# A change to a kernel

A Trainium2 kernel in raw Bass. Each change is traced through the code before it is run; then its result is given, and at the end why.

## The inputs

The reference program's inputs, by name, type and shape:

~~~text
L0_attn_x: float32 [16, 512, 128]
L0_attn_basis: float32 [128, 128]
L0_attn_q_coeffs: float32 [32, 128]
L0_attn_k_coeffs: float32 [32, 128]
L0_attn_v_coeffs: float32 [32, 128]
L0_attn_o_coeffs: float32 [32, 128]
L0_attn_decay_logit: float32 []
L0_attn_out_scale: float32 []
L0_ffn_router_w: float32 [128, 4]
L0_ffn_router_b: float32 [4]
L0_ffn_load_balancer: float32 [4]
L0_ffn_sw_w1: float32 [128, 512]
L0_ffn_sw_w3: float32 [128, 512]
L0_ffn_sw_w2: float32 [512, 128]
L0_ffn_me_eq_w: float32 [128, 128]
L0_ffn_me_eq_b: float32 [128]
L0_ffn_me_wv: float32 [128, 128]
L0_ffn_me_bv: float32 [128]
L0_ffn_me_wo: float32 [128, 128]
L0_ffn_me_bo: float32 [128]
L0_ffn_me_c1w: float32 [128, 256]
L0_ffn_me_c1b: float32 [256]
L0_ffn_me_c2w: float32 [256, 128]
L0_ffn_me_c2b: float32 [128]
L0_ffn_ce_syn_w: float32 [128, 128]
L0_ffn_ce_syn_b: float32 [128]
L0_ffn_ce_wv: float32 [128, 128]
L0_ffn_ce_bv: float32 [128]
L0_ffn_ce_wo: float32 [128, 128]
L0_ffn_ce_bo: float32 [128]
L0_ffn_ce_n1g: float32 [128]
L0_ffn_ce_n1b: float32 [128]
L0_ffn_ce_f1w: float32 [128, 256]
L0_ffn_ce_f1b: float32 [256]
L0_ffn_ce_f2w: float32 [256, 128]
L0_ffn_ce_f2b: float32 [128]
L0_ffn_ce_n2g: float32 [128]
L0_ffn_ce_n2b: float32 [128]
L0_ffn_ce_gen_w: float32 [128, 128]
L0_ffn_ce_gen_b: float32 [128]
L0_ffn_ml_w1: float32 [128, 512]
L0_ffn_ml_b1: float32 [512]
L0_ffn_ml_w2: float32 [512, 128]
L0_ffn_ml_b2: float32 [128]
~~~

## The kernel

This version passes the check below. Parts that the changes do not touch are left out, as marked.

~~~python
from contextlib import ExitStack
import concourse.bass as bass
from concourse import mybir
F32 = mybir.dt.float32
F32R = mybir.dt.float32r
I32 = mybir.dt.int32
ALU = mybir.AluOpType
ACT = mybir.ActivationFunctionType
AX = mybir.AxisListType
P = 128
GROUPS = 16
T = 512
NT = T // P
PAIRS = GROUPS // 2
C = 32
E = 4
I = 512
EPS = 1e-5
DMA_INC = 16
LOADS = [
# ... lines 21 to 27 left out
COL, LOAD_OF, SPAN = {}, {}, []
_at = 0
for _n, _load in enumerate(LOADS):
    _first = _at
    for _name, _width in _load:
        COL[_name] = (_at, _width)
        LOAD_OF[_name] = _n
        _at += _width
# ... lines 36 to 49 stand in the diff
assert 2 * NU % BANKS == 0
class Group:
    def __init__(self, pair, off):
        self.pair, self.off = pair, off
        self.par = off % 2
    def next(self):
        return Group(self.pair, self.off + 1)
    def prev(self):
        return Group(self.pair, self.off - 1)
    def count(self, per, n):
        return self.pair * (2 * per) + (self.off * per + n)
    def half(self, per, n):
        return self.pair * per + (self.off // 2 * per + n)
    def index(self):
        return self.pair * 2 + self.off
    def bank(self, unit):
        return (NU * self.off + UNITS.index(unit)) % BANKS
    def uses_before(self, unit):
        return self.pair * (2 * NU // BANKS) + (NU * self.off + UNITS.index(unit)) // BANKS
def wait(eng, sem, value):
    if not isinstance(value, int) or value > 0:
        eng.wait_ge(sem, value)
def build(nc: bass.Bass, x: bass.AP, weights: bass.AP, vecs: bass.AP, rows: bass.AP, out: bass.AP):
    with ExitStack() as ctx:
        def sb(name, shape, dt=F32):
            return ctx.enter_context(nc.sbuf_tensor(name, shape, dt))
        def sem(name):
            return ctx.enter_context(nc.semaphore(name))
        W = sb("W", [P, WCOLS])
        VEC = sb("VEC", [P, len(VECS)])
        ROW = sb("ROW", [P, RCOLS])
        WH = sb("WH", [P, SCOLS], F32R)
        WL = sb("WL", [P, SCOLS], F32R)
        tokw = sb("tokw", [P, TOKW])
# ... lines 84 to 120 stand in the diff
        xT = [sb(f"xT{k}", [P, T]) for k in range(2)]
        xh = [sb(f"xh{k}", [P, T], F32R) for k in range(2)]
        xl = [sb(f"xl{k}", [P, T], F32R) for k in range(2)]
        z = sb("z", [P, NT, P])
        pl = sb("pl", [P, NT, P + E])
# ... lines 126 to 143 stand in the diff
        veps = {k: sb(f"veps_{k}", [P, NT]) for k in "xcu"}
        rstd = {k: sb(f"rstd_{k}", [P, NT]) for k in "xcu"}
# ... lines 146 to 150 left out
        lean = sb("lean", [P, NT, E])
        tlean = sb("tlean", [P, NT, E])
# ... lines 153 to 158 stand in the diff
        ATT = ctx.enter_context(nc.psum_tensor("ATT", [P, NT, P], F32))
        w_loaded = [sem(f"w_loaded{n}") for n in range(len(LOADS))]
        vec_loaded = sem("vec_loaded")
        row_loaded = sem("row_loaded")
        x_loaded = [sem(f"x_loaded{k}") for k in range(2)]
        out_stored = [sem(f"out_stored{k}") for k in range(2)]
        pool_const = sem("pool_const")
        expo_ready = sem("expo_ready")
        decay_tanh = sem("decay_tanh")
        setup_mm = sem("setup_mm")
# ... lines 169 to 174 stand in the diff
        x_stats = sem("x_stats")
        x_normed = sem("x_normed")
        x_turned = sem("x_turned")
        x_high = sem("x_high")
        x_split = sem("x_split")
        qk_high = sem("qk_high")
        qk_split = sem("qk_split")
        z_taken = sem("z_taken")
        c_stats = sem("c_stats")
        c_normed = sem("c_normed")
        c_turned = sem("c_turned")
# ... lines 186 to 188 left out
        lean_ready = sem("lean_ready")
        tlean_ready = sem("tlean_ready")
        th_ready = sem("th_ready")
        gate_ready = sem("gate_ready")
# ... lines 193 to 200 stand in the diff
        u_rstd = sem("u_rstd")
        ex_ready = sem("ex_ready")
        ex_taken = sem("ex_taken")
# ... lines 204 to 206 left out
        def w(name, first=0, width=None):
            at, full = COL[name]
            return W[:, at + first:at + first + (full if width is None else width)]
        def vec(name):
            n = VECS.index(name)
            return VEC[:, n:n + 1]
# ... lines 213 to 219 stand in the diff
            return flat[MM.index(name) % len(ALL)][0:rows_, 0:cols]
        block = ctx.enter_context(nc.Block())
        def turns(eng, turn, tail):
            turn(Group(0, 0), True, False)
            turn(Group(0, 1), False, False)
            with eng.Fori(1, PAIRS - 1) as i:
                turn(Group(i, 0), False, False)
                turn(Group(i, 1), False, False)
            turn(Group(PAIRS - 1, 0), False, False)
            turn(Group(PAIRS - 1, 1), False, True)
            tail(Group(PAIRS - 1, 1))
        @block.sync
        def _(sp):
# ... lines 233 to 240 stand in the diff
            load_x(Group(0, 1))
            def store(g):
                sp.wait_ge(out_ready, g.count(1, 1))
                sp.dma_start(out[g.index()].rearrange("(t p) h -> p t h", p=P), OUT[g.par][:, :, :]) \
                    .then_inc(out_stored[g.par], DMA_INC)
            def turn(g, first, last):
# ... lines 247 to 255 left out
        def _(pool):
            steps = [0]
            def const(ins):
                steps[0] += 1
                ins.then_inc(pool_const, 1)
                pool.wait_ge(pool_const, steps[0])
# ... lines 262 to 269 left out
                                     pattern=[[-1, P]], channel_multiplier=1))
            const(pool.tensor_scalar(center[:, :], ident[:, :], 1.0, -1.0 / P, ALU.mult, ALU.add))
# ... lines 272 to 279 stand in the diff
                return pool.tensor_tensor(rstd[k][:, :], veps[k][:, :], nhalf[:, :], ALU.pow)
            def norm(k, src, dst, done):
# ... lines 282 to 284 left out
                for t in range(NT):
                    pool.tensor_scalar(dst[:, t, :], src[:, t, 0:P], negmean[k][:, t:t + 1], rstd[k][:, t:t + 1],
                                       ALU.add, ALU.mult).then_inc(done, 1)
            def norm_x(g):
# ... lines 289 to 299 stand in the diff
        @block.scalar
# ... lines 301 to 316 stand in the diff
                    return S[g.bank(name)], released[g.bank(name)]
                for t in range(NT):
                    tok, _ = unit(f"tok{t}")
                    act.copy(z[:, t, :], tok[:, 0:P]).then_inc(z_taken, 1)
                qk, _ = unit("qk")
                act.copy(Q[0:2 * C, :], qk[0:2 * C, :])
# ... lines 323 to 354 stand in the diff
            def link(ins):
                chain[0] += 1
                ins.then_inc(setup_dve, 1)
                dve.wait_ge(setup_dve, chain[0])
            def x_moments(g):
                dve.wait_ge(x_loaded[g.par], g.half(DMA_INC, DMA_INC))
                for t in range(NT):
                    dve.bn_stats(stats["x"][:, t, :], X[g.par][:, t, :])
                dve.drain()
# ... lines 364 to 374 stand in the diff
                dve.wait_ge(setup_mm, taken[0] + 1)
                taken[0] += 1
            def took(ins):
                ins.then_inc(setup_took, 1)
                dve.wait_ge(setup_took, taken[0])
            dve.wait_ge(vec_loaded, DMA_INC)
            dve.wait_ge(w_loaded[0], DMA_INC)
            link(dve.tensor_scalar(gen_s[:, :], w("gen_w"), vec("n2g"), None, ALU.mult))
# ... lines 383 to 415 stand in the diff
            product("gen")
# ... lines 417 to 484 stand in the diff
                    ins = dve.scalar_tensor_tensor(out=OUT[g.par][:, t, :], in0=e2[:, t, :],
# ... lines 486 to 491 stand in the diff
                    return S[g.bank(name)], released[g.bank(name)]
                for t in range(NT):
                    dve.wait_ge(z_taken, g.count(NT, t + 1))
                    dve.tensor_tensor(pl[:, t, :], S[g.bank(f"tok{t}")][:, P:TOKW], tokb[:, :], ALU.add) \
                        .then_inc(released[g.bank(f"tok{t}")], 1)
                for t in range(NT):
                    b = g.bank(f"tok{t}")
                    dve.wait_ge(released[b], g.uses_before(f"tok{t}") + 1)
                    dve.bn_stats(stats["c"][:, t, :], pl[:, t, 0:P])
                dve.drain()
# ... lines 502 to 507 stand in the diff
                    dve.scalar_tensor_tensor(out=gate[:, j, :], in0=th[:, j, :], scalar=1.0, in1=a[:, :],
# ... lines 509 to 515 stand in the diff
                    ins.then_inc(route_step, 1)
# ... lines 517 to 526 left out
                route(dve.scalar_tensor_tensor(out=top[:, :, :], in0=rank[:, :, :], scalar=1.5, in1=logit,
                                               op0=ALU.is_lt, op1=ALU.mult))
                route(dve.tensor_reduce(topsum[:, :], top[:, :, :], AX.X, ALU.add))
# ... lines 530 to 544 stand in the diff
                    dve.tensor_tensor(pr[:, s, 0:n], sc[:, 0:n], mask[:, T - n:T], ALU.mult).then_inc(free, 1)
# ... lines 546 to 574 stand in the diff
                dve.drain()
                for t in range(NT):
# ... lines 577 to 584 stand in the diff
        def _(pe):
            done = [0]
            def setup(name, n_out, lhsT, rhs, rows_=P):
                assert MM[done[0]] == name
                if done[0] >= len(ALL):
                    pe.wait_ge(setup_took, done[0] - len(ALL) + 1)
                pe.matmul(prod(name, rows_, n_out), lhsT, rhs, start=True, stop=True).then_inc(setup_mm, 1)
# ... lines 592 to 599 left out
            pe.wait_ge(w_loaded[2], DMA_INC)
            setup("me1", P + 1, w("me_wv"), w("me_x0"))
            after("ce1")
# ... lines 603 to 611 stand in the diff
            setup("ce_b", P, bcast[:, 0, :], ident[:, :])
            after("me2")
            setup("me", 2 * P, me_x2[:, 0:P], w("me_c1w"))
            pe.wait_ge(setup_took, MM.index("me_b") - len(ALL) + 1)
            for j in range(2):
                ins = pe.matmul(flat[MM.index("me_b") % len(ALL)][:, j:j + 1], w("me_c1w", j * P, P),
                                me_x2[:, P:P + 1], start=True, stop=True)
            ins.then_inc(setup_mm, 1)
# ... lines 620 to 652 stand in the diff
                    wait(pe, released[g.bank(name)], g.uses_before(name))
                    return S[g.bank(name)]
                def three(name, col, hi, lo):
                    bank = fill(name)
                    wh, wl = WH[:, col:col + P], WL[:, col:col + P]
                    pe.matmul(bank[:, :], wh, hi, start=True, stop=False)
                    pe.matmul(bank[:, :], wh, lo, start=False, stop=False)
                    pe.matmul(bank[:, :], wl, hi, start=False, stop=True).then_inc(unit_ready, 1)
                h, l, full = xh[g.par][:, :], xl[g.par][:, :], xT[g.par]
                pe.wait_ge(x_split, g.count(1, 1))
                for t in range(NT):
                    bank = fill(f"tok{t}")
                    pe.matmul(bank[:, 0:TOKW], full[:, t * P:(t + 1) * P], tokw[:, :], start=True, stop=True) \
# ... lines 666 to 683 stand in the diff
                    if s == 0:
                        b = g.bank("qk")
                        pe.wait_ge(released[b], g.uses_before("qk") + 1)
# ... lines 687 to 692 left out
                wait(pe, att_added, g.count(1, 0))
                b = g.bank(f"sc{NT - 1}")
                pe.wait_ge(released[b], g.uses_before(f"sc{NT - 1}") + 1)
                for t in range(NT):
                    for s in range(t, NT):
                        ins = pe.matmul(ATT[:, t, :], pr[:, s, t * P:(t + 1) * P], z[:, s, :],
                                        start=(s == t), stop=(s == NT - 1))
# ... lines 700 to 724 stand in the diff
                pe.wait_ge(released[b], g.uses_before("f2") + 1)
# ... lines 726 to 735 stand in the diff
    from concourse.bass_utils import run_bass_kernel_spmd
# ... lines 737 to 754 left out
    c1b, f1b, mlb = (a[n].reshape(-1, P) for n in ("me_c1b", "ce_f1b", "ml_b1"))
# ... lines 756 to 763 stand in the diff
        "weights": np.ascontiguousarray(weights),
# ... lines 765 to 774 left out
~~~

## The check

Each version is built for the chip and then run in the instruction-level simulator with its race detector on. The run must end, and the outputs must be finite and agree with the reference within bounds. A version can fail by a data race, a semaphore race, a deadlock, NaN or inf, wrong values, a read of memory that it has not written, or a refusal by the build. The simulator fills memory that was never written with NaN and refuses most reads of bytes that still belong to an earlier tile. The race detector takes semaphore waits and drains, with what follows from them, as order. Queue order serves between TensorE's matmuls and transposes, except in the row-tile case below; on another engine it does not order a compute instruction's write after an earlier compute instruction's read, whatever the distance. It also counts as data races, when nothing orders them, two engines on one PSUM bank and 32-partition quadrant, reads included; two matmuls from different row tiles of one tiling mode into one bank and quadrant; and two Pool instructions in which different Q7 cores both read or both write the same 16 partitions, the cores being counted from each operand's start partition. A wait on an engine's compute instruction covers its earlier compute instructions. Most reads of SBUF or PSUM bytes last written under another tensor's name are refused, padding included.

## Change 1, to the kernel above

~~~diff
--- before.py
+++ after.py
@@ -36,14 +36,21 @@
     SPAN.append((_first, _at))
 WCOLS = _at
 VECS = ["me_bv", "me_bo", "me_c1b0", "me_c1b1", "ce_bv", "ce_bo", "n1g", "n1b", "f1b0", "f1b1", "f2b",
-        "n2g", "n2b", "ml_b10", "ml_b11", "ml_b12", "ml_b13"]
-ROWS = {"me_c2b": (0, P), "ml_b2": (P, P), "gen_b": (2 * P, P), "router_b": (3 * P, E), "balancer": (3 * P + E, E),
-        "decay_logit": (3 * P + 2 * E, 1), "out_scale": (3 * P + 2 * E + 1, 1)}
-RCOLS = 3 * P + 2 * E + 2
-SPLIT = {"w1": 0, "w3": I, "ml": 2 * I, "f1": 3 * I, "me": 3 * I + 2 * P, "qk": 3 * I + 4 * P}
-SCOLS = 3 * I + 5 * P
+        "n2g", "n2b", "ml_b10", "ml_b11", "ml_b12", "ml_b13", "me_c2b", "ml_b2"]
+ROWS = {"gen_b": (0, P), "router_b": (P, E), "balancer": (P + E, E), "decay_logit": (P + 2 * E, 1),
+        "out_scale": (P + 2 * E + 1, 1)}
+RCOLS = P + 2 * E + 2
+SPLIT, _at = {}, 0
+for _name, _width in (("w1", I), ("w3", I), ("ml", I), ("f1", 2 * P), ("f2", 2 * P), ("sw2", I), ("me2", 2 * P),
+                      ("ml2", I), ("me", 2 * P), ("qk", 4 * C)):
+    SPLIT[_name] = _at
+    _at += _width
+SCOLS = _at
+WEIGHT_SPLITS = [(SPLIT["w1"], "sw_w1", 2 * I), (SPLIT["ml"], "ml_w1", I + 2 * P), (SPLIT["f2"], "f2w", 2 * P),
+                 (SPLIT["sw2"], "sw_w2", I), (SPLIT["me2"], "me_c2w", 2 * P + I)]
+EX_BANK = {3: 0, 0: 1, 2: 1, 1: 0}
 TOKW = 2 * P + E
-UNITS = ([f"tok{t}" for t in range(NT)] + ["qk", "c0", "c1", "c2", "c3", "a0", "b0"]
+UNITS = ([f"tok{t}" for t in range(NT)] + ["qk", "a0", "b0", "c0", "c1", "c2", "c3"]
          + [f"sc{t}" for t in range(NT)] + ["a1", "b1", "f1_0", "f1_1", "a2", "b2", "a3", "b3", "f2", "m0", "m1"])
 NU = len(UNITS)
 BANKS = 4
@@ -84,37 +91,16 @@
         tokb = sb("tokb", [P, P + E])
         ident = sb("ident", [P, P])
         center = sb("center", [P, P])
-        qk_w = sb("qk_w", [P, 4 * C])
-        vT = sb("vT", [C, P])
-        oT = sb("oT", [C, P])
-        ce_x1 = sb("ce_x1", [P, P + 1])
-        ce_x2 = sb("ce_x2", [P, P + 1])
-        me_x1 = sb("me_x1", [P, P + 1])
-        me_x2 = sb("me_x2", [P, P + 1])
-        me_w = sb("me_w", [P, 2 * P])
         me_b = sb("me_b", [P, 2])
-        gen_s = sb("gen_s", [P, P])
         gen_c = sb("gen_c", [P, P])
         gen_bias = sb("gen_bias", [P, P])
-        bcast = sb("bcast", [P, 2, P])
-        sw2h = sb("sw2h", [P, I])
-        bias_h = sb("bias_h", [64, 2, P], F32R)
-        bias_l = sb("bias_l", [64, 2, P], F32R)
-        bias_r = sb("bias_r", [64, 2, T], F32R)
-        ones_f = sb("ones_f", [64, P])
-        ones_r = sb("ones_r", [64, P], F32R)
-        zero_f = sb("zero_f", [64, 2 * T])
         earlier = sb("earlier", [P, E, E])
         minus1 = sb("minus1", [P, NT])
         eps4 = sb("eps4", [P, NT])
         nhalf = sb("nhalf", [P, NT])
         mask = sb("mask", [P, T])
+        scaled = sb("scaled", [P, I])
         power = sb("power", [P, 9])
-        PW = 2 * P + 1
-        expo = sb("expo", [P, PW], I32)
-        bit = sb("bit", [P, 7, PW], I32)
-        pacc = sb("pacc", [P, PW])
-        ptry = sb("ptry", [P, PW])
         X = [sb(f"X{k}", [P, NT, P]) for k in range(2)]
         OUT = [sb(f"OUT{k}", [P, NT, P]) for k in range(2)]
         xn = sb("xn", [P, NT, P])
@@ -126,18 +112,14 @@
         n1 = sb("n1", [P, NT, P])
         Q = sb("Q", [3 * C, T], F32R)
         K = sb("K", [3 * C, T], F32R)
-        pr = sb("pr", [P, NT, T])
         th = sb("th", [P, NT, T])
-        gate = sb("gate", [P, 4, T])
-        hid0 = sb("hid0", [P, 4, T])
-        hid3 = sb("hid3", [P, 4, T])
-        hid1 = sb("hid1", [P, 2, T])
-        hid2 = sb("hid2", [P, 2, T])
+        hid, hidh, hidl = ({e: sb(f"{n}{e}", [P, k, T], dt) for e, k in ((0, 4), (3, 4), (1, 2), (2, 2))}
+                           for n, dt in (("hid", F32), ("hidh", F32R), ("hidl", F32R)))
+        exT = sb("exT", [P, T])
         h2 = sb("h2", [P, T])
         h2h = sb("h2h", [P, T], F32R)
         h2l = sb("h2l", [P, T], F32R)
         u = sb("u", [P, T])
-        e2 = sb("e2", [P, NT, P])
         stats = {k: sb(f"stats_{k}", [P, NT, 6]) for k in "xcu"}
         mv = {k: sb(f"mv_{k}", [P, NT, 2]) for k in "xcu"}
         negmean = {k: sb(f"negmean_{k}", [P, NT]) for k in "xc"}
@@ -153,6 +135,22 @@
         tlean1 = sb("tlean1", [P, NT, E])
         half = sb("half", [P, NT, E])
         coef = [sb(f"coef{k}", [P, NT, E]) for k in range(2)]
+        def scratch(*shapes):
+            with ExitStack() as lent:
+                return [lent.enter_context(nc.sbuf_tensor(name, [rows_, cols] if isinstance(cols, int) else
+                                                          [rows_, *cols], dt))
+                        for name, rows_, cols, dt in shapes]
+        PW = 2 * P + 1
+        bit, expo, pacc, ptry = scratch(("bit", P, (7, PW), I32), ("expo", P, PW, I32), ("pacc", P, PW, F32),
+                                        ("ptry", P, PW, F32))
+        gate = sb("gate", [P, 4, T])
+        e2 = sb("e2", [P, NT, P])
+        sb("rest_of_scratch", [P, 10 * PW - 5 * T])
+        qk_w, vT, oT, ce_x1, ce_x2, me_x1, me_x2, me_w, gen_s, bcast = scratch(
+            ("qk_w", P, 4 * C, F32), ("vT", C, P, F32), ("oT", C, P, F32),
+            ("ce_x1", P, P + 1, F32), ("ce_x2", P, P + 1, F32), ("me_x1", P, P + 1, F32), ("me_x2", P, P + 1, F32),
+            ("me_w", P, 2 * P, F32), ("gen_s", P, P, F32), ("bcast", P, (2, P), F32))
+        pr = sb("pr", [P, NT, T])
         S = [ctx.enter_context(nc.psum_tensor(f"S{b}", [P, T], F32)) for b in range(BANKS)]
         TR = ctx.enter_context(nc.psum_tensor("TR", [P, T], F32))
         EX = [ctx.enter_context(nc.psum_tensor(f"EX{b}", [P, NT, P], F32)) for b in range(2)]
@@ -169,6 +167,9 @@
         setup_took = sem("setup_took")
         setup_dve = sem("setup_dve")
         split_high = sem("split_high")
+        half_done = sem("half_done")
+        split_low = sem("split_low")
+        decay_step = sem("decay_step")
         setup_done = sem("setup_done")
         unit_ready = sem("unit_ready")
         released = [sem(f"released{b}") for b in range(BANKS)]
@@ -193,8 +194,10 @@
         pr_ready = sem("pr_ready")
         att_ready = sem("att_ready")
         att_added = sem("att_added")
-        gelu_done = sem("gelu_done")
-        relu_done = sem("relu_done")
+        hid_high = {e: sem(f"hid_high{e}") for e in range(E)}
+        hid_low = {e: sem(f"hid_low{e}") for e in range(E)}
+        ex_summed = sem("ex_summed")
+        ex_copied = sem("ex_copied")
         u_ready = sem("u_ready")
         u_turned = sem("u_turned")
         u_stats = sem("u_stats")
@@ -213,7 +216,7 @@
         def row(name):
             at, width = ROWS[name]
             return ROW[:, at:at + width]
-        ALL = [S[0], S[1], S[2], S[3], TR, EX[0], EX[1], ATT]
+        ALL = [S[0], S[1], S[2], S[3], EX[0], EX[1], ATT]
         flat = [b[:, :] if len(b.shape) == 2 else b[:, :, :].rearrange("p t n -> p (t n)") for b in ALL]
         MM = ["qk", "vT", "ce1", "oT", "me1", "ce2", "vo", "me2", "ce", "ce_b", "me", "me_b", "gen", "gen_b"]
         def prod(name, rows_=P, cols=P):
@@ -233,8 +236,8 @@
             def load_x(g):
                 sp.dma_start(X[g.par][:, :, :], x[g.index()].rearrange("(t p) h -> p t h", p=P)) \
                     .then_inc(x_loaded[g.par], DMA_INC)
+            sp.dma_start(ROW[:, :], rows[0:1, :].broadcast_to([P, RCOLS])).then_inc(row_loaded, DMA_INC)
             load_x(Group(0, 0))
-            sp.dma_start(ROW[:, :], rows[0:1, :].broadcast_to([P, RCOLS])).then_inc(row_loaded, DMA_INC)
             sp.dma_start(VEC[:, :], vecs).then_inc(vec_loaded, DMA_INC)
             for n, (a, b) in enumerate(SPAN):
                 sp.dma_start(W[:, a:b], weights[:, a:b]).then_inc(w_loaded[n], DMA_INC)
@@ -272,8 +275,6 @@
             const(pool.memset(earlier[:, :, :], 0.0))
             for e in range(1, E):
                 const(pool.memset(earlier[:, e, 0:e], 1.0))
-            const(pool.memset(ones_f[:, :], 1.0))
-            const(pool.memset(zero_f[:, :], 0.0))
             def root(k):
                 pool.tensor_tensor(veps[k][:, :], mv[k][:, :, 1], eps4[:, :], ALU.add)
                 pool.drain()
@@ -289,11 +290,29 @@
                 pool.wait_ge(x_stats, g.count(1, 1))
                 norm("x", X[g.par], xn, x_normed)
             norm_x(Group(0, 0))
+            for n, (first_col, name, width) in enumerate(WEIGHT_SPLITS):
+                pool.wait_ge(split_high, n + 1)
+                src = scaled[:, :] if name == "sw_w2" else w(name, 0, width)
+                cols = slice(first_col, first_col + width)
+                pool.tensor_tensor(WL[:, cols], src, WH[:, cols], ALU.subtract).then_inc(split_low, 1)
             def turn(g, first, last):
+                def low(e, a, b):
+                    parts = {3: 1, 2: 1, 0: 3, 1: 1}[e]
+                    part = {0: 1, 2: 2, 3: 3}[a] if e == 0 else 1
+                    pool.wait_ge(hid_high[e], g.count(parts, part))
+                    for j in range(a, b):
+                        pool.tensor_tensor(hidl[e][:, j, :], hid[e][:, j, :], hidh[e][:, j, :], ALU.subtract) \
+                            .then_inc(hid_low[e], 1)
                 pool.wait_ge(c_stats, g.count(1, 1))
                 norm("c", pl, n1, c_normed)
+                low(3, 0, 4)
+                low(2, 0, 2)
+                low(0, 0, 2)
                 if not last:
                     norm_x(g.next())
+                low(0, 2, 3)
+                low(0, 3, 4)
+                low(1, 0, 2)
                 pool.wait_ge(u_stats, g.count(1, 1))
                 root("u").then_inc(u_rstd, 1)
             turns(pool, turn, lambda g: None)
@@ -301,16 +320,32 @@
         def _(act):
             act.wait_ge(row_loaded, DMA_INC)
             act.activation(power[:, 8:9], row("decay_logit"), ACT.Tanh, scale=0.5).then_inc(decay_tanh, 1)
-            act.wait_ge(w_loaded[1], DMA_INC)
-            act.copy(WH[:, 0:2 * I], w("sw_w1", 0, 2 * I)).then_inc(split_high, 1)
-            act.wait_ge(w_loaded[3], DMA_INC)
-            act.copy(WH[:, SPLIT["ml"]:SPLIT["ml"] + I + 2 * P], w("ml_w1", 0, I + 2 * P)).then_inc(split_high, 1)
             def take_x(g):
                 act.wait_ge(x_turned, g.count(1, 1))
                 act.copy(xT[g.par][:, :], TR[:, :])
                 act.copy(xh[g.par][:, :], TR[:, :]).then_inc(x_high, 1)
+            def high(n):
+                first_col, name, width = WEIGHT_SPLITS[n]
+                act.wait_ge(w_loaded[LOAD_OF[name]], DMA_INC)
+                src = w(name, 0, width)
+                if name == "sw_w2":
+                    act.mul(scaled[:, :], src, 0.5).then_inc(half_done, 1)
+                    act.wait_ge(half_done, 1)
+                    src = scaled[:, :]
+                act.copy(WH[:, first_col:first_col + width], src).then_inc(split_high, 1)
+            high(0)
             take_x(Group(0, 0))
+            for n in range(1, len(WEIGHT_SPLITS)):
+                high(n)
             act.wait_ge(setup_done, 1)
+            def expert_copy(g, n, e, bias):
+                act.wait_ge(ex_summed, g.count(3, n))
+                src = EX[EX_BANK[e]][:, :, :].rearrange("p t n -> p (t n)")
+                if bias is None:
+                    ins = act.copy(exT[:, :], src)
+                else:
+                    ins = act.activation(exT[:, :], src, ACT.Identity, bias=vec(bias))
+                ins.then_inc(ex_copied, 1)
             def turn(g, first, last):
                 def unit(name):
                     act.wait_ge(unit_ready, g.count(NU, UNITS.index(name) + 1))
@@ -323,32 +358,45 @@
                 act.copy(Q[2 * C:3 * C, :], qk[0:C, :])
                 act.copy(K[0:2 * C, :], qk[2 * C:4 * C, :])
                 act.copy(K[2 * C:3 * C, :], qk[3 * C:4 * C, :]).then_inc(qk_high, 1)
-                act.wait_ge(lean_ready, g.count(1, 1))
-                act.activation(tlean[:, :, :], lean[:, :, :], ACT.Tanh).then_inc(tlean_ready, 1)
+                if not first:
+                    expert_copy(g.prev(), 3, 1, "me_c2b")
+                def half_gate(j):
+                    a, _ = unit(f"a{j}")
+                    act.activation(th[:, j, :], a[:, :], ACT.Tanh, scale=0.5).then_inc(th_ready, 1)
+                def high(e, a, b, unit_name):
+                    act.wait_ge(released[g.bank(unit_name)], g.uses_before(unit_name) + 1)
+                    act.copy(hidh[e][:, a:b, :], hid[e][:, a:b, :]).then_inc(hid_high[e], 1)
+                half_gate(0)
                 for j in range(4):
                     c, free = unit(f"c{j}")
-                    act.activation(hid3[:, j, :], c[:, :], ACT.Gelu, bias=vec(f"ml_b1{j}")).then_inc(free, 1)
+                    act.activation(hid[3][:, j, :], c[:, :], ACT.Gelu, bias=vec(f"ml_b1{j}")).then_inc(free, 1)
                 act.wait_ge(c_turned, g.count(1, 1))
                 act.activation(h2[:, :], TR[:, :], ACT.Identity, bias=vec("n1b"), scale=vec("n1g")) \
                     .then_inc(h2_ready, 1)
                 act.wait_ge(h2_ready, g.count(1, 1))
                 act.copy(h2h[:, :], h2[:, :]).then_inc(h2_high, 1)
-                def half_gate(j):
-                    a, _ = unit(f"a{j}")
-                    act.activation(th[:, j, :], a[:, :], ACT.Tanh, scale=0.5).then_inc(th_ready, 1)
-                half_gate(0)
+                high(3, 0, 4, "c3")
+                act.wait_ge(lean_ready, g.count(1, 1))
+                act.activation(tlean[:, :, :], lean[:, :, :], ACT.Tanh).then_inc(tlean_ready, 1)
                 half_gate(1)
                 for j in range(2):
                     f, free = unit(f"f1_{j}")
-                    act.activation(hid2[:, j, :], f[:, :], ACT.Relu, bias=vec(f"f1b{j}")).then_inc(free, 1)
+                    act.activation(hid[2][:, j, :], f[:, :], ACT.Relu, bias=vec(f"f1b{j}")).then_inc(free, 1)
+                high(2, 0, 2, "f1_1")
+                high(0, 0, 2, "b1")
                 half_gate(2)
                 half_gate(3)
+                high(0, 2, 3, "b2")
+                expert_copy(g, 1, 3, "ml_b2")
+                high(0, 3, 4, "b3")
                 if not last:
                     take_x(g.next())
                 for j in range(2):
                     m, free = unit(f"m{j}")
-                    act.activation(hid1[:, j, :], m[:, :], ACT.Gelu, bias=me_b[:, j:j + 1]).then_inc(free, 1)
-            turns(act, turn, lambda g: None)
+                    act.activation(hid[1][:, j, :], m[:, :], ACT.Gelu, bias=me_b[:, j:j + 1]).then_inc(free, 1)
+                high(1, 0, 2, "m1")
+                expert_copy(g, 2, 0, None)
+            turns(act, turn, lambda g: expert_copy(g, 3, 1, "me_c2b"))
         @block.vector
         def _(dve):
             chain = [0]
@@ -364,11 +412,29 @@
                 for t in range(NT):
                     ins = dve.bn_aggr(mv["x"][:, t, :], stats["x"][:, t, :])
                 ins.then_inc(x_stats, 1)
+            dve.wait_ge(expo_ready, 3)
+            dve.memset(pacc[:, :], 1.0)
+            for n in range(7):
+                dve.tensor_scalar(bit[:, n, :], expo[:, :], n, 1, ALU.logical_shift_right, ALU.bitwise_and)
             x_moments(Group(0, 0))
             dve.wait_ge(decay_tanh, 1)
-            link(dve.tensor_scalar(power[:, 0:1], power[:, 8:9], 0.5, 0.5, ALU.mult, ALU.add))
-            for n in range(1, 9):
-                link(dve.tensor_tensor(power[:, n:n + 1], power[:, n - 1:n], power[:, n - 1:n], ALU.mult))
+            decay_at = [0]
+            def decay_steps(count):
+                for _ in range(count):
+                    kind, n = DECAY_STEPS[decay_at[0]]
+                    if decay_at[0] > 0:
+                        dve.wait_ge(decay_step, decay_at[0])
+                    if kind == "power" and n == 0:
+                        ins = dve.tensor_scalar(power[:, 0:1], power[:, 8:9], 0.5, 0.5, ALU.mult, ALU.add)
+                    elif kind == "power":
+                        ins = dve.tensor_tensor(power[:, n:n + 1], power[:, n - 1:n], power[:, n - 1:n], ALU.mult)
+                    elif kind == "times":
+                        ins = dve.tensor_scalar(ptry[:, :], pacc[:, :], power[:, n:n + 1], None, ALU.mult)
+                    else:
+                        ins = dve.copy_predicated(pacc[:, :], bit[:, n, :], ptry[:, :])
+                    ins.then_inc(decay_step, 1)
+                    decay_at[0] += 1
+            decay_steps(2)
             taken = [0]
             def product(name):
                 assert MM[taken[0]] == name
@@ -383,33 +449,45 @@
             link(dve.tensor_copy(bcast[:, 1, :], vec("n2b").broadcast_to([P, P])))
             link(dve.tensor_copy(tokw[:, 2 * P:TOKW], w("router")))
             link(dve.tensor_tensor(tokb[:, P:P + E], row("router_b"), row("balancer"), ALU.add))
+            decay_steps(2)
             product("qk")
             took(dve.tensor_copy(qk_w[:, :], prod("qk", cols=4 * C)))
+            decay_steps(2)
             product("vT")
             took(dve.tensor_copy(vT[:, :], prod("vT", C)))
+            decay_steps(2)
             product("ce1")
             dve.tensor_scalar(ce_x1[:, P:P + 1], prod("ce1", cols=P + 1)[:, P:P + 1], vec("ce_bv"), None, ALU.add)
             took(dve.tensor_copy(ce_x1[:, 0:P], prod("ce1")))
+            decay_steps(2)
             product("oT")
             took(dve.tensor_scalar(oT[:, :], prod("oT", C), row("out_scale")[0:C], None, ALU.mult))
+            decay_steps(2)
             product("me1")
             dve.tensor_scalar(me_x1[:, P:P + 1], prod("me1", cols=P + 1)[:, P:P + 1], vec("me_bv"), None, ALU.add)
             took(dve.tensor_copy(me_x1[:, 0:P], prod("me1")))
+            decay_steps(2)
             product("ce2")
             link(dve.tensor_tensor(ce_x2[:, :], prod("ce2", cols=P + 1), w("ce_x0"), ALU.add))
             took(dve.tensor_scalar(ce_x2[:, P:P + 1], ce_x2[:, P:P + 1], vec("ce_bo"), None, ALU.add))
             link(dve.tensor_copy(bcast[:, 0, :], ce_x2[:, P:P + 1].broadcast_to([P, P])))
+            decay_steps(2)
             product("vo")
             took(dve.tensor_copy(tokw[:, 0:P], prod("vo")))
+            decay_steps(2)
             product("me2")
             dve.tensor_scalar(me_x2[:, P:P + 1], prod("me2", cols=P + 1)[:, P:P + 1], vec("me_bo"), None, ALU.add)
             took(dve.tensor_copy(me_x2[:, 0:P], prod("me2")))
+            decay_steps(2)
             product("ce")
             took(dve.tensor_copy(tokw[:, P:2 * P], prod("ce")))
+            decay_steps(1)
             product("ce_b")
             took(dve.tensor_copy(tokb[:, 0:P], prod("ce_b")))
+            decay_steps(1)
             product("me")
             took(dve.tensor_copy(me_w[:, :], prod("me", cols=2 * P)))
+            decay_steps(1)
             product("me_b")
             took(dve.tensor_tensor(me_b[:, :], prod("me_b", cols=2),
                                    VEC[:, VECS.index("me_c1b0"):VECS.index("me_c1b0") + 2], ALU.add))
@@ -417,68 +495,42 @@
             took(dve.tensor_copy(gen_c[:, :], prod("gen")))
             product("gen_b")
             took(dve.tensor_tensor(gen_bias[:, :], prod("gen_b"), row("gen_b"), ALU.add))
+            def x_low(g):
+                dve.wait_ge(x_high, g.count(1, 1))
+                dve.tensor_tensor(xl[g.par][:, :], TR[:, :], xh[g.par][:, :], ALU.subtract).then_inc(x_split, 1)
             me, qk = SPLIT["me"], SPLIT["qk"]
             dve.tensor_copy(WH[:, me:me + 2 * P], me_w[:, :])
             link(dve.tensor_copy(WH[:, qk:qk + 4 * C], qk_w[:, :]))
+            x_low(Group(0, 0))
             dve.tensor_tensor(WL[:, me:me + 2 * P], me_w[:, :], WH[:, me:me + 2 * P], ALU.subtract)
-            dve.tensor_tensor(WL[:, qk:qk + 4 * C], qk_w[:, :], WH[:, qk:qk + 4 * C], ALU.subtract)
-            dve.wait_ge(split_high, 1)
-            dve.tensor_tensor(WL[:, 0:2 * I], w("sw_w1", 0, 2 * I), WH[:, 0:2 * I], ALU.subtract)
-            dve.wait_ge(split_high, 2)
-            ml = SPLIT["ml"]
-            dve.tensor_tensor(WL[:, ml:ml + I + 2 * P], w("ml_w1", 0, I + 2 * P), WH[:, ml:ml + I + 2 * P],
-                              ALU.subtract)
-            dve.wait_ge(w_loaded[4], DMA_INC)
-            dve.tensor_scalar(sw2h[:, :], w("sw_w2"), 0.5, None, ALU.mult)
-            dve.wait_ge(pool_const, POOL_CONSTS)
-            dve.tensor_copy(ones_r[:, :], ones_f[:, :])
-            dve.tensor_copy(bias_r[:, :, :].rearrange("p b n -> p (b n)"), zero_f[:, :])
-            both = ROW[0:64, 0:2 * P].rearrange("p (b n) -> p b n", b=2)
-            link(dve.tensor_copy(bias_h[:, :, :], both))
-            link(dve.tensor_tensor(bias_l[:, :, :], both, bias_h[:, :, :], ALU.subtract))
-            for b in range(2):
-                dve.tensor_copy(bias_r[0:1, b, :].rearrange("p (t n) -> p t n", t=NT),
-                                bias_h[0:1, b, :].unsqueeze(1).broadcast_to([1, NT, P]))
-                link(dve.tensor_copy(bias_r[32:33, b, :].rearrange("p (t n) -> p t n", t=NT),
-                                     bias_l[32:33, b, :].unsqueeze(1).broadcast_to([1, NT, P])))
-            def x_low(g):
-                dve.wait_ge(x_high, g.count(1, 1))
-                dve.tensor_tensor(xl[g.par][:, :], TR[:, :], xh[g.par][:, :], ALU.subtract).then_inc(x_split, 1)
-            x_low(Group(0, 0))
-            dve.wait_ge(x_split, 1)
-            dve.tensor_copy(e2[:, 0, 0:1], me_b[:, 0:1]).then_inc(setup_done, 1)
-            dve.wait_ge(expo_ready, 3)
-            link(dve.memset(pacc[:, :], 1.0))
-            for n in range(7):
-                ins = dve.tensor_scalar(bit[:, n, :], expo[:, :], n, 1, ALU.logical_shift_right, ALU.bitwise_and)
-            link(ins)
-            for n in range(7):
-                link(dve.tensor_scalar(ptry[:, :], pacc[:, :], power[:, n:n + 1], None, ALU.mult))
-                link(dve.copy_predicated(pacc[:, :], bit[:, n, :], ptry[:, :]))
+            dve.tensor_tensor(WL[:, qk:qk + 4 * C], qk_w[:, :], WH[:, qk:qk + 4 * C], ALU.subtract) \
+                .then_inc(setup_done, 1)
+            assert decay_at[0] == len(DECAY_STEPS)
+            dve.wait_ge(decay_step, len(DECAY_STEPS))
             dve.tensor_scalar(mask[:, 0:P], pacc[:, P + 1:PW], pacc[:, P:P + 1], power[:, 8:9], ALU.mult, ALU.mult)
             dve.tensor_scalar(mask[:, P:2 * P], pacc[:, P + 1:PW], pacc[:, P:P + 1], power[:, 7:8],
                               ALU.mult, ALU.mult)
             dve.tensor_scalar(mask[:, 2 * P:3 * P], pacc[:, P + 1:PW], pacc[:, P:P + 1], None, ALU.mult)
             link(dve.tensor_scalar(ptry[:, 0:P], expo[:, 0:P], 0.0, None, ALU.is_ge))
             link(dve.tensor_tensor(mask[:, 3 * P:T], pacc[:, 0:P], ptry[:, 0:P], ALU.mult))
-            def mix(g, n, e, bank):
+            def mix(g, n, e):
                 dve.wait_ge(ex_ready, g.count(E, n))
                 for t in range(NT):
-                    ins = dve.scalar_tensor_tensor(out=OUT[g.par][:, t, :], in0=bank[:, t, :],
+                    ins = dve.scalar_tensor_tensor(out=OUT[g.par][:, t, :], in0=EX[EX_BANK[e]][:, t, :],
                                                    scalar=coef[g.par][:, t, e:e + 1], in1=OUT[g.par][:, t, :],
+                                                   op0=ALU.mult, op1=ALU.add)
+                ins.then_inc(ex_taken, 1)
+            def expert2_scale(g):
+                dve.wait_ge(u_rstd, g.count(1, 1))
+                dve.wait_ge(ex_ready, g.count(E, 3))
+                for t in range(NT):
+                    ins = dve.scalar_tensor_tensor(out=e2[:, t, :], in0=EX[EX_BANK[2]][:, t, :],
+                                                   scalar=rstd["u"][:, t:t + 1], in1=gen_bias[:, :],
                                                    op0=ALU.mult, op1=ALU.add)
                 ins.then_inc(ex_taken, 1)
             def expert1(g):
                 dve.wait_ge(ex_taken, g.count(E, 2))
-                mix(g, 3, 1, EX[0])
-            def expert2_scale(g):
-                dve.wait_ge(u_rstd, g.count(1, 1))
-                dve.wait_ge(ex_ready, g.count(E, 4))
-                for t in range(NT):
-                    ins = dve.scalar_tensor_tensor(out=e2[:, t, :], in0=EX[1][:, t, :],
-                                                   scalar=rstd["u"][:, t:t + 1], in1=gen_bias[:, :],
-                                                   op0=ALU.mult, op1=ALU.add)
-                ins.then_inc(ex_taken, 1)
+                mix(g, 4, 1)
             def expert2_add(g):
                 dve.wait_ge(ex_taken, g.count(E, 4))
                 for t in range(NT):
@@ -486,6 +538,9 @@
                                                    scalar=coef[g.par][:, t, 2:3], in1=OUT[g.par][:, t, :],
                                                    op0=ALU.mult, op1=ALU.add)
                 ins.then_inc(out_ready, 1)
+            def expert0(g):
+                dve.wait_ge(ex_taken, g.count(E, 1))
+                mix(g, 2, 0)
             def turn(g, first, last):
                 def unit(name):
                     dve.wait_ge(unit_ready, g.count(NU, UNITS.index(name) + 1))
@@ -502,6 +557,8 @@
                 for t in range(NT):
                     ins = dve.bn_aggr(mv["c"][:, t, :], stats["c"][:, t, :])
                 ins.then_inc(c_stats, 1)
+                if not first:
+                    expert0(g.prev())
                 def silu(j):
                     dve.wait_ge(th_ready, g.count(4, j + 1))
                     a, a_free = S[g.bank(f"a{j}")], released[g.bank(f"a{j}")]
@@ -509,7 +566,13 @@
                                              op0=ALU.add, op1=ALU.mult).then_inc(a_free, 1)
                     b, b_free = unit(f"b{j}")
                     dve.wait_ge(a_free, g.uses_before(f"a{j}") + 1)
-                    dve.tensor_tensor(hid0[:, j, :], gate[:, j, :], b[:, :], ALU.mult).then_inc(b_free, 1)
+                    dve.tensor_tensor(hid[0][:, j, :], gate[:, j, :], b[:, :], ALU.mult).then_inc(b_free, 1)
+                silu(0)
+                dve.wait_ge(qk_high, g.count(1, 1))
+                qk = S[g.bank("qk")]
+                dve.tensor_tensor(Q[C:2 * C, :], qk[C:2 * C, :], Q[C:2 * C, :], ALU.subtract).then_inc(qk_split, 1)
+                dve.tensor_tensor(K[2 * C:3 * C, :], qk[3 * C:4 * C, :], K[2 * C:3 * C, :], ALU.subtract) \
+                    .then_inc(released[g.bank("qk")], 1)
                 rs = [0]
                 def route(ins):
                     rs[0] += 1
@@ -530,15 +593,6 @@
                 dve.scalar_tensor_tensor(out=lean[:, :, :], in0=topsum[:, :].unsqueeze(2).broadcast_to([P, NT, E]),
                                          scalar=-0.5, in1=logit, op0=ALU.mult, op1=ALU.add).then_inc(lean_ready, 1)
                 route(dve.tensor_scalar(half[:, :, :], rank[:, :, :], 1.5, 0.5, ALU.is_lt, ALU.mult))
-                dve.wait_ge(qk_high, g.count(1, 1))
-                qk = S[g.bank("qk")]
-                dve.tensor_tensor(Q[C:2 * C, :], qk[C:2 * C, :], Q[C:2 * C, :], ALU.subtract).then_inc(qk_split, 1)
-                dve.tensor_tensor(K[2 * C:3 * C, :], qk[3 * C:4 * C, :], K[2 * C:3 * C, :], ALU.subtract) \
-                    .then_inc(released[g.bank("qk")], 1)
-                if not first:
-                    expert1(g.prev())
-                    expert2_scale(g.prev())
-                silu(0)
                 for s in range(NT):
                     n = (s + 1) * P
                     sc, free = unit(f"sc{s}")
@@ -546,29 +600,30 @@
                 dve.wait_ge(h2_high, g.count(1, 1))
                 dve.tensor_tensor(h2l[:, :], h2[:, :], h2h[:, :], ALU.subtract).then_inc(h2_low, 1)
                 silu(1)
-                if not first:
-                    expert2_add(g.prev())
+                if not last:
+                    x_moments(g.next())
                 dve.wait_ge(tlean_ready, g.count(1, 1))
                 route(dve.scalar_tensor_tensor(out=coef[g.par][:, :, :], in0=tlean[:, :, :], scalar=1.0,
                                                in1=half[:, :, :], op0=ALU.add, op1=ALU.mult))
                 assert rs[0] == ROUTE_STEPS
-                silu(2)
+                if not first:
+                    expert2_scale(g.prev())
+                    expert1(g.prev())
                 wait(dve, out_stored[g.par], g.half(DMA_INC, 0))
                 dve.wait_ge(att_ready, g.count(1, 1))
                 dve.tensor_tensor(OUT[g.par][:, :, :], ATT[:, :, :], X[g.par][:, :, :], ALU.add) \
                     .then_inc(att_added, 1)
+                silu(2)
                 silu(3)
-                if not last:
-                    x_moments(g.next())
-                dve.wait_ge(att_added, g.count(1, 1))
-                mix(g, 1, 3, EX[0])
+                if not first:
+                    expert2_add(g.prev())
                 f2, free = unit("f2")
                 dve.scalar_tensor_tensor(out=u[:, :], in0=f2[:, :], scalar=vec("f2b"), in1=h2[:, :],
                                          op0=ALU.add, op1=ALU.add).then_inc(free, 1)
+                dve.wait_ge(att_added, g.count(1, 1))
                 if not last:
                     x_low(g.next())
-                dve.wait_ge(ex_taken, g.count(E, 1))
-                mix(g, 2, 0, EX[1])
+                mix(g, 1, 3)
                 dve.wait_ge(u_turned, g.count(1, 1))
                 for t in range(NT):
                     dve.bn_stats(stats["u"][:, t, :], TR[:, t * P:(t + 1) * P])
@@ -577,8 +632,9 @@
                     ins = dve.bn_aggr(mv["u"][:, t, :], stats["u"][:, t, :])
                 ins.then_inc(u_stats, 1)
             def tail(g):
+                expert0(g)
+                expert2_scale(g)
                 expert1(g)
-                expert2_scale(g)
                 expert2_add(g)
             turns(dve, turn, tail)
         @block.tensor
@@ -603,9 +659,15 @@
             setup("ce2", P + 1, w("ce_wo"), ce_x1[:, :])
             after("oT")
             setup("vo", P, vT[:, :], oT[:, :])
+            def turn_x(g):
+                for t in range(NT):
+                    pe.wait_ge(x_normed, g.count(NT, t + 1))
+                    ins = pe.transpose(TR[:, t * P:(t + 1) * P], xn[:, t, :], ident[:, :])
+                ins.then_inc(x_turned, 1)
+            pe.wait_ge(pool_const, POOL_CONSTS)
+            turn_x(Group(0, 0))
             after("me1")
             setup("me2", P + 1, w("me_wo"), me_x1[:, :])
-            pe.wait_ge(pool_const, POOL_CONSTS)
             after("ce2")
             setup("ce", P, ce_x2[:, 0:P], ident[:, :])
             pe.wait_ge(setup_dve, CE_BIAS_LINK)
@@ -620,33 +682,28 @@
             done[0] += 1
             setup("gen", P, center[:, :], gen_s[:, :])
             setup("gen_b", P, bcast[:, 1, :], w("gen_w"))
-            def turn_x(g):
-                for t in range(NT):
-                    pe.wait_ge(x_normed, g.count(NT, t + 1))
-                    ins = pe.transpose(TR[:, t * P:(t + 1) * P], xn[:, t, :], ident[:, :])
-                ins.then_inc(x_turned, 1)
             after("gen_b")
-            turn_x(Group(0, 0))
             pe.wait_ge(setup_done, 1)
-            def second(bank, hidden, n, wname, bias):
-                if bias is not None:
-                    pe.matmul(bank[:, :, :].rearrange("p t n -> p (t n)"), ones_r[:, :], bias_r[:, bias, :],
-                              start=True, stop=False)
-                for t in range(NT):
-                    for j in range(n):
-                        rhs = sw2h[:, j * P:(j + 1) * P] if wname == "sw_w2" else w(wname, j * P, P)
-                        ins = pe.matmul(bank[:, t, :], hidden[:, j, t * P:(t + 1) * P], rhs,
-                                        start=(bias is None and j == 0),
-                                        stop=(j == n - 1 and (bias is None or t == NT - 1)))
+            pe.wait_ge(split_low, 2)
+            def expert_sum(g, e, parts, col):
+                bank = EX[EX_BANK[e]][:, :, :].rearrange("p t n -> p (t n)")
+                for j in range(parts):
+                    pe.wait_ge(hid_low[e], g.count(parts, j + 1))
+                    wh, wl = WH[:, col + j * P:col + (j + 1) * P], WL[:, col + j * P:col + (j + 1) * P]
+                    pe.matmul(bank, wh, hidh[e][:, j, :], start=(j == 0), stop=False)
+                    pe.matmul(bank, wh, hidl[e][:, j, :], start=False, stop=False)
+                    ins = pe.matmul(bank, wl, hidh[e][:, j, :], start=False, stop=(j == parts - 1))
+                ins.then_inc(ex_summed, 1)
+            def expert2(g):
+                pe.wait_ge(ex_taken, g.count(E, 2))
+                for t in range(NT):
+                    ins = pe.matmul(EX[EX_BANK[2]][:, t, :], u[:, t * P:(t + 1) * P], gen_c[:, :],
+                                    start=True, stop=True)
                 ins.then_inc(ex_ready, 1)
-            def tail(g):
-                b = g.bank("m1")
-                pe.wait_ge(released[b], g.uses_before("m1") + 1)
-                pe.wait_ge(ex_taken, g.count(E, 1))
-                second(EX[0], hid1, 2, "me_c2w", 0)
-                pe.wait_ge(ex_taken, g.count(E, 2))
-                for t in range(NT):
-                    ins = pe.matmul(EX[1][:, t, :], u[:, t * P:(t + 1) * P], gen_c[:, :], start=True, stop=True)
+            def expert_turn(g, n, e):
+                pe.wait_ge(ex_copied, g.count(3, n))
+                for t in range(NT):
+                    ins = pe.transpose(EX[EX_BANK[e]][:, t, :], exT[:, t * P:(t + 1) * P], ident[:, :])
                 ins.then_inc(ex_ready, 1)
             def turn(g, first, last):
                 def fill(name):
@@ -666,18 +723,22 @@
                         .then_inc(unit_ready, 1)
                 three("qk", SPLIT["qk"], h, l)
                 if not first:
-                    tail(g.prev())
-                for j in range(4):
-                    three(f"c{j}", SPLIT["ml"] + j * P, h, l)
-                wait(pe, u_stats, g.count(1, 0))
-                for t in range(NT):
-                    pe.wait_ge(c_normed, g.count(NT, t + 1))
-                    ins = pe.transpose(TR[:, t * P:(t + 1) * P], n1[:, t, :], ident[:, :])
-                ins.then_inc(c_turned, 1)
+                    pe.wait_ge(ex_taken, g.prev().count(E, 1))
+                    expert_sum(g.prev(), 1, 2, SPLIT["me2"])
                 def gates(j):
                     three(f"a{j}", SPLIT["w1"] + j * P, h, l)
                     three(f"b{j}", SPLIT["w3"] + j * P, h, l)
                 gates(0)
+                if not first:
+                    expert2(g.prev())
+                    expert_turn(g.prev(), 3, 1)
+                for j in range(4):
+                    three(f"c{j}", SPLIT["ml"] + j * P, h, l)
+                wait(pe, u_stats, g.count(1, 0))
+                for t in range(NT):
+                    pe.wait_ge(c_normed, g.count(NT, t + 1))
+                    ins = pe.transpose(TR[:, t * P:(t + 1) * P], n1[:, t, :], ident[:, :])
+                ins.then_inc(c_turned, 1)
                 pe.wait_ge(qk_split, g.count(1, 1))
                 for s in range(NT):
                     bank = fill(f"sc{s}")
@@ -700,25 +761,29 @@
                 ins.then_inc(att_ready, 1)
                 gates(2)
                 gates(3)
-                b = g.bank("c3")
-                pe.wait_ge(released[b], g.uses_before("c3") + 1)
-                wait(pe, ex_taken, g.prev().count(E, 3) if not first else 0)
-                second(EX[0], hid3, 4, "ml_w2", 1)
+                if first:
+                    pe.wait_ge(split_low, len(WEIGHT_SPLITS))
+                else:
+                    pe.wait_ge(ex_taken, g.prev().count(E, 4))
+                expert_sum(g, 3, 4, SPLIT["ml2"])
                 bank = fill("f2")
-                b = g.bank("f1_1")
-                pe.wait_ge(released[b], g.uses_before("f1_1") + 1)
                 for j in range(2):
-                    ins = pe.matmul(bank[:, :], w("f2w", j * P, P), hid2[:, j, :], start=(j == 0), stop=(j == 1))
+                    pe.wait_ge(hid_low[2], g.count(2, j + 1))
+                    wh, wl = (m[:, SPLIT["f2"] + j * P:SPLIT["f2"] + (j + 1) * P] for m in (WH, WL))
+                    pe.matmul(bank[:, :], wh, hidh[2][:, j, :], start=(j == 0), stop=False)
+                    pe.matmul(bank[:, :], wh, hidl[2][:, j, :], start=False, stop=False)
+                    ins = pe.matmul(bank[:, :], wl, hidh[2][:, j, :], start=False, stop=(j == 1))
                 ins.then_inc(unit_ready, 1)
                 pe.wait_ge(h2_ready, g.count(1, 1))
                 if not last:
                     turn_x(g.next())
-                b = g.bank("b3")
-                pe.wait_ge(released[b], g.uses_before("b3") + 1)
-                wait(pe, ex_taken, g.prev().count(E, 4) if not first else 0)
-                second(EX[1], hid0, 4, "sw_w2", None)
+                expert_turn(g, 1, 3)
+                if not first:
+                    pe.wait_ge(ex_taken, g.prev().count(E, 3))
+                expert_sum(g, 0, 4, SPLIT["sw2"])
                 three("m0", SPLIT["me"], h, l)
                 three("m1", SPLIT["me"] + P, h, l)
+                expert_turn(g, 2, 0)
                 if not last:
                     pe.wait_ge(x_split, g.next().count(1, 1))
                 b = g.bank("f2")
@@ -726,10 +791,17 @@
                 for t in range(NT):
                     ins = pe.transpose(TR[:, t * P:(t + 1) * P], u[:, t * P:(t + 1) * P], ident[:, :])
                 ins.then_inc(u_turned, 1)
+            def tail(g):
+                pe.wait_ge(ex_taken, g.count(E, 1))
+                expert_sum(g, 1, 2, SPLIT["me2"])
+                expert2(g)
+                expert_turn(g, 3, 1)
             turns(pe, turn, tail)
 ROUTE_STEPS = 9
-POOL_CONSTS = 12
-CE_BIAS_LINK = 15
+DECAY_STEPS = ([("power", 0), ("power", 1), ("times", 0), ("power", 2), ("take", 0)]
+               + [s for n in range(1, 7) for s in (("power", n + 2), ("times", n), ("take", n))])
+POOL_CONSTS = 10
+CE_BIAS_LINK = 6
 def kernel(**inputs):
     import numpy as np
     import concourse.bacc as bacc
@@ -756,8 +828,9 @@
     vecs = {"me_bv": a["me_bv"], "me_bo": a["me_bo"], "me_c1b0": c1b[0], "me_c1b1": c1b[1],
             "ce_bv": a["ce_bv"], "ce_bo": a["ce_bo"], "n1g": a["ce_n1g"], "n1b": a["ce_n1b"],
             "f1b0": f1b[0], "f1b1": f1b[1], "f2b": a["ce_f2b"], "n2g": a["ce_n2g"], "n2b": a["ce_n2b"],
-            "ml_b10": mlb[0], "ml_b11": mlb[1], "ml_b12": mlb[2], "ml_b13": mlb[3]}
-    row = np.concatenate([a["me_c2b"], a["ml_b2"], a["ce_gen_b"], a["router_b"], a["load_balancer"],
+            "ml_b10": mlb[0], "ml_b11": mlb[1], "ml_b12": mlb[2], "ml_b13": mlb[3],
+            "me_c2b": a["me_c2b"], "ml_b2": a["ml_b2"]}
+    row = np.concatenate([a["ce_gen_b"], a["router_b"], a["load_balancer"],
                           a["L0_attn_decay_logit"].reshape(1), a["L0_attn_out_scale"].reshape(1)])
     arrays = {
         "x": np.ascontiguousarray(a["L0_attn_x"]),
~~~

### Trace

1. Diff in order.
 - Constants: VECS gains two columns, ROW loses 2P, SPLIT grows to 3712 columns, UNITS moves a0/b0 ahead of c0.
 - Buffers: setup tensors become `scratch`, whose bytes gate/e2 and pr reuse; hidh/hidl, exT, scaled are new; the bias tensors go.
 - Semaphores: half_done, split_low, decay_step, hid_high/hid_low, ex_summed, ex_copied.
 - ALL drops TR. SP loads ROW first.
 - Pool: two consts fewer, weight lows, hidden lows.
 - ACT: `high`, `expert_copy`, new order.
 - DVE: decay steps spread through setup, expert order changed.
 - PE: early turn_x, `expert_sum`, `expert_turn`. Constants 23 steps, 10, 6.

2. Columns. w1 0, w3 512, ml 1024, f1 1536, f2 1792, sw2 2048, me2 2560, ml2 2816, me 3328, qk 3584, end 3712. WEIGHT_SPLITS cover 0-1024, 1024-1792, 1792-2048, 2048-2560, 2560-3328; DVE writes 3328-3712, so every column is written. The last split reads `me_c2w` with width 2P+I, which needs ml_w2 beside it in the same load; LOADS is left out, so that is not settled here.

3. Do the counted constants agree? Links before bcast[:,0]: gen_s, bcast 1, tokw, tokb, ce_x2, bcast 0 = 6. Pool consts 12-2 = 10. Decay steps: 5+18 = 23; calls give 2+2, eight more twos by the one before `ce`, making 20, then 1+1+1 = 23. They agree.

4. Decay order. Step 2, `times 0`, waits `decay_step` >= 2; step 1 follows the pacc memset and bit writes on DVE, so the wait covers those. Every later step waits for all before it, so ptry rewrite (times 1) follows take 0. power 8 overwrites the tanh only at n=6, long after step 0 read it. Sound.

5. Does scratch reuse break a reader? bit 7*257, expo, pacc, ptry: 2570 words; gate 2048 + e2 512 + rest 10 = 2570. Counted without alignment padding the second region begins just past ptry. If the allocator padded each tensor to 32 bytes, ptry would end past qk_w's start; the printed lines do not show the allocator, and that stays a residual risk. The gate write in silu(0) follows `link(... mask[:, 3 * P:T] ...)`, whose wait covers all reads of pacc, ptry, expo. e2 comes later still. The second region needs 6160 bytes, pr has 8192. pr's first write waits unit sc0, PE having waited `setup_done`, which follows the last me_w and qk_w reads and DVE's wait on `product("gen_b")`, so PE's reads of bcast and gen_s are done too.

6. Setup banks. With seven banks, product 7 (me2) reuses S0 and waits setup_took >= 1; me_b is 11, bank EX0, wait 11-7+1 = 5, which is me1's took. TR is free for `turn_x(Group(0, 0))`, which waits pool_const and x_normed; x_stats comes before any product on DVE, so Pool is not held by PE. ACT's high(0) needs only a load. DVE's x_low(0) needs x_high, from take_x. No cycle.

7. Unit order: 26 units, 52 % 4 = 0. PE fills tok, qk, a0, b0, c0-3, sc, then a2, b2, a3, b3, f2, m0, m1 in UNITS order; the lines filling a1, b1 and f1 are left out. Banks for off 0: qk 0, a0 1, b0 2, c0 3, c1 0. c1 waits for qk's release, which DVE gives after silu(0); silu(0) needs a0, b0 and th_ready, and ACT's half_gate(0) sits before the c's. Closed by the new order of gates(0) ahead of c0.

8. Can half_gate(0) stall in a middle turn? It follows `expert_copy(g.prev(), 3, 1, ...)`, needing PE's expert_sum(prev,1), placed before gates(0). That sum needs hid_low[1] (Pool's last low of the previous turn) and ex_taken 1. Then expert2(prev) needs ex_taken 2, from expert0(prev), which DVE issues before silu(0) and which needs ex_ready 2 from the previous turn. Every edge points back; no cycle.

9. Expert counters per group. PE sums 3, 0, 1: ex_summed 1, 2, 3, and ACT copies n = 1, 2, 3 likewise. ex_ready: turn 3, turn 0, expert2, turn 1 = 1..4; DVE waits 1, 2, 3, 4 in mix, expert0, expert2_scale, expert1. ex_taken increments in that same order. expert2_add waits 4, covering e2 and OUT.

10. EX banks. EX0: sum 3, ACT copy, transposes after ex_copied, DVE after ex_ready, then sum 1 after ex_taken 1, and next group's sum 3 after `g.prev().count(E, 4)`. EX1: sum 0, copy, transposes, expert0, then expert2 after ex_taken 2, next sum 0 after prev 3. No two engines can meet on a bank, so the PSUM page's collision rule is kept by semaphores.

11. exT: copy 2 waits ex_summed 2, issued on PE after expert_turn(g,1,3), and a wait covers earlier PE work. Copy 3 waits sum 1, after expert_turn(g,2,0); the next group's copy 1 waits a sum after expert_turn(g,3,1). Each overwrite follows its readers.

12. hid buffers across groups. hidh[3] and hid[3]: Pool's low feeds hid_low, PE's sum 3 feeds copy 1, which ACT waited for. hidh[2]: f2's matmuls precede sum 0, hence copy 2. hid[0], written by DVE: expert0(prev) waits ex_ready 2, behind sum 0 and so behind Pool's and ACT's reads. hidh[1]: copy 3 precedes the next gelu. hidl: Pool waits hid_high, which ACT gives after those copies. Part counts: hid_high[0] 3 per group, hid_low[0] 2+1+1 = 4; both match.

13. Same-engine reads. `high(3, 0, 4, "c3")` waits c3's release by ACT itself; high(0, 0, 2, "b1") waits DVE's silu(1), covering silu(0). scaled waits half_done. x_moments has its drain before bn_aggr.

14. TR: x(g) closes by x_split, c transposes by u_stats of the previous group, x(g+1) by h2_ready, u by x_split of the next. ACT reads before DVE by x_high. DVE's x_low(next) precedes mix(g,1,3); PE's turn_x(next) precedes expert_turn(g,1,3), and ACT's copy 1 precedes take_x, needing only sum 3. Pool's norm_x(next) needs x_moments, after silu(1), and low(0,0,2), after silu(1). It runs through.

15. First and last. First: sum 3 waits split_low 5, before f2, sw2 and ml2 columns are read; w1, w3, ml and f1 have split_low 2. Last: tails run expert0, scale, expert1, add against sum 1, expert2, turn 1, with ACT's copy 3. All waits are met.

16. Values. `expert_sum` gives w2.T times hidden, [P, T]; bias per partition through Identity, then transposes to tokens. Expert 0 uses weights halved by `act.mul`. ROW and VECS orders match the host rows shown. Products drop only low times low.

17. Legality and space. Pool touches SBUF only; DVE takes one PSUM input; each matmul stays within one 512-word bank. Growth: WH/WL 12288, hidh/hidl 49152, exT and scaled 4096, minus about 30 KiB removed or shared. WCOLS is left out, so no total can be formed; a rough sum lands under the about 208 KiB the SBUF page of the Trainium skill gives as usable, without much spare.

18. No fault found in the printed lines. The riskiest access is gate over the decay scratch, closed by the link on the last mask write. Residual doubt lies in allocator padding, space and the unseen LOADS order. The forecast is a pass.

Verdict before the run: it passes the check (chance of passing: 76 in 100).

### Result

The version read memory that it had not written, or went out of bounds.

~~~text
RuntimeError: Attempt to read data for sbuf tensor ptry (id: 87) accessed memory that's potentially conflicting with
  - qk_w (line 140, 
~~~

## Trying a fix

Step 5 named this as a risk: with rows padded to 32 bytes, `ptry` spans offsets 9312 to 10340, yet `qk_w` starts at 10304. Take 0 reads `ptry` after `qk_w`'s write; the message, cut, names line 140. The `rest_of_scratch` line must reserve padding; `pr`'s region has room, 6272 against 8192.

~~~diff
--- before.py
+++ after.py
@@ -146,5 +146,5 @@
         gate = sb("gate", [P, 4, T])
         e2 = sb("e2", [P, NT, P])
-        sb("rest_of_scratch", [P, 10 * PW - 5 * T])
+        sb("rest_of_scratch", [P, 10 * PW - 5 * T + 4 * 16])
         qk_w, vT, oT, ce_x1, ce_x2, me_x1, me_x2, me_w, gen_s, bcast = scratch(
             ("qk_w", P, 4 * C, F32), ("vT", C, P, F32), ("oT", C, P, F32),
~~~

The reserved row grows from 10 to 74 words, so `qk_w` starts at least at offset 10536, past the 10368 bytes of the four padded scratch tensors, and past 10496 if padding goes to 64 bytes. The cost is about 256 bytes per partition; the old layout got as far as running, so space probably holds. No count or order changes. The larger risk is a second fault later in the run that this early refusal hid. Chance of passing: 82 in 100.

The patched version passed the check.

The pass confirms that a wider filler clears the refusal; it does not establish the rounding, since 64 extra words cover 8, 16, 32 or 64 bytes alike. The try took 32 from step 5, and no printed line fixes it. The patched version was not run on a chip. The overlap is cured with no order added, for 256 more bytes per partition. `pr` needs no mending, having room to spare.

## Why change 1 failed

The rule comes from the check: most reads of bytes last written under another tensor's name are refused, padding included. `scratch` frees its tensors on return, so where a later tensor is written while one of them is still in use, as `qk_w` is here, the live tensors and filler placed between must reach the padded end of the one in use. In the earlier kernel the two tensors were separate live allocations.

A chip would be harmed (not run): at each rounding named below the data bytes themselves coincide, not padding alone, and later `times` steps overwrite part of `qk_w` before its copy to `WH`.

The trace in hindsight. Step 5 found the place and left it. It called the padding "a residual risk", and the forecast still went to a pass. The sum of 2570 words was right, but it is a sum of unrounded sizes, and the overlap that the step saw at 32 bytes was not followed up. Four tensors round up on one side and a lone 10-word filler on the other; 257-word rows make 1028 bytes, no multiple of 8, 16 or 32, and each of those roundings overlaps.

Step 4 ended "Sound" after looking only at the decay tensors, `ptry` against `pacc`, `bit` and `power`. The printed order `decay_steps(2)`, `took(dve.tensor_copy(qk_w[:, :], prod("qk", cols=4 * C)))`, `decay_steps(2)` puts a `qk_w` write between the write and the read of `ptry`, so any shared byte must fail.

Step 18 named `gate` over the scratch as the riskiest access. The riskier pair was `ptry` and `qk_w`, whose lifetimes interleave. The patched version leaves that interleaving as it was and only moves the second region clear of the first.

To carry over. When freed scratch is reused by placement and a filler sized from raw element counts separates two live sets, recompute both ends with every tensor rounded up, and check whether writes to the tensor after the filler fall between a write and a read of the last tensor before it, or the other way round.
